# A change to a kernel

A Trainium2 kernel in raw Bass. Each change is traced through the code before it is run; then its result is given, and at the end why.

## The inputs

From the reference program:

~~~python
kernel_name = 'mk_decoder_postln_d1_seqx_r4_d3e54d'
~~~

The reference program's inputs, by name, type and shape:

~~~text
x: float32 [8, 256, 512]
ctx_2048: float32 [8, 256, 512]
L0_attn_Wi: float32 [512, 512]
L0_attn_Wf: float32 [512, 512]
L0_attn_Wg: float32 [512, 512]
L0_attn_w_norm: float32 [512]
L0_attn_Wo: float32 [512, 512]
L0_xattn_w: float32 [512]
L0_xattn_u: float32 [512]
L0_ffn_w_gate_up: float32 [2816, 512]
L0_ffn_w_down: float32 [512, 1408]
~~~

## The kernel

This version passes the check below. Parts that the changes do not touch are left out, as marked.

~~~python
import concourse.bass as bass
from concourse import mybir
from contextlib import ExitStack
F32 = mybir.dt.float32
F32R = mybir.dt.float32r
F16 = mybir.dt.float16
BF16 = mybir.dt.bfloat16
ALU = mybir.AluOpType
ACT = mybir.ActivationFunctionType
AX = mybir.AxisListType
P = 128
BATCHES, T, D, I = 8, 256, 512, 1408
DB = D // P
TB = T // P
IB = I // P
# ... lines 16 to 21 left out
CHUNKS = [(0, 512), (512, 512), (1024, I - 1024)]
NC = len(CHUNKS)
UP_LOADS = 2 * IB // 2
LOADS = UP_LOADS + DB
RING = 3
ROWS = 2 * IB + DB
SPREADS = (ROWS + 3) // 4
PROJ = 6
def decoder_layer(nc, xT, x, cT, wfT, wiT, wgT, w_norm, woT, w, u, w_gate_up, w_down, out):
    ctx = ExitStack()
    with ctx:
        def sb(name, shape, dt=F32):
            return ctx.enter_context(nc.sbuf_tensor(name, shape, dt))
        def sem(name):
            return ctx.enter_context(nc.semaphore(name))
        def wait(eng, s, value):
            if not isinstance(value, int) or value > 0:
                eng.wait_ge(s, value)
        def wait_apart(eng, s, value):
            eng.wait_ge(consts_ready, 1)
# ... lines 42 to 48 left out
        zero_bias = sb("zero_bias", [P, 1])
# ... lines 50 to 54 left out
        w_col = sb("w_col", [P, DB])
        u_col = sb("u_col", [P, DB])
        decay_col = sb("decay_col", [P, DB])
        past_bias = sb("past_bias", [P, DB])
        now_bias = sb("now_bias", [P, DB])
# ... lines 60 to 68 left out
        x_sb = sb("x_sb", [P, TB, D])
# ... lines 70 to 74 left out
        z1 = inp[:, :, :].rearrange("p (t a) c -> p t (a c)", t=TB)
        msq = sb("msq", [P, TB])
        rms = sb("rms", [P, TB])
# ... lines 78 to 114 left out
        proj_ps = ctx.enter_context(nc.psum_tensor("proj_ps", [P, 2, 512], F32))
        turn_ps = ctx.enter_context(nc.psum_tensor("turn_ps", [P, 1024], F32))
        slot_ps = ctx.enter_context(nc.psum_tensor("slot_ps", [P, 2, 1024], F32))
# ... lines 118 to 138 left out
        halves = list(staging)
        identity_zeroed = sem("identity_zeroed")
        identity_ready = sem("identity_ready")
        consts_ready = sem("consts_ready")
        cols_loaded = sem("cols_loaded")
# ... lines 144 to 146 left out
        ig_low = sem("ig_low")
        wo_low_ready = sem("wo_low_ready")
        biases_ready = sem("biases_ready")
        decay_col_ready = sem("decay_col_ready")
        row_loaded = [sem(f"row_loaded{r}") for r in range(RING)]
        row_max_ready = sem("row_max_ready")
        row_scale_ready = sem("row_scale_ready")
        row_inv_ready = sem("row_inv_ready")
        rows_rounded = sem("rows_rounded")
        rows_turned = sem("rows_turned")
        rows_kept = sem("rows_kept")
        scales_spread = sem("scales_spread")
        scales_kept = sem("scales_kept")
        xT_loaded = sem("xT_loaded")
        x_loaded = sem("x_loaded")
# ... lines 162 to 177 left out
        rms_ready = sem("rms_ready")
        wo_done = sem("wo_done")
        z1_ready = sem("z1_ready")
# ... lines 181 to 186 left out
        k_turned = sem("k_turned")
        e_past_ready = sem("e_past_ready")
        e_now_ready = sem("e_now_ready")
        ev_past_ready = sem("ev_past_ready")
# ... lines 191 to 201 left out
        y_ready = sem("y_ready")
# ... lines 203 to 311 left out
        def _(pe):
# ... lines 313 to 319 left out
            def project(b, k):
                m, half = k // 2, k % 2
                if k == 0:
                    pe.wait_ge(x_high_ready, b + 1)
                    pe.wait_ge(x_low_ready, b + 1)
                if isinstance(b, int) and b == 0:
                    pe.wait_ge(half_high, 2 * m + 2)
                    if m == 0:
                        pe.wait_ge(f_low, 2)
                    else:
                        pe.wait_ge(ig_low, 2 * m)
                if k < 2:
                    wait(pe, z1_ready, b * TB - TB + k + 1)
                else:
                    pe.wait_ge(proj_read, b * PROJ + k - 1)
                for j in range(2):
                    e = slice((half * 2 + j) * P, (half * 2 + j + 1) * P)
                    last = product(proj_ps[:, k % 2, j * T:(j + 1) * T],
                                   [(proj_high[:, m, d, e], proj_low[:, m, d, e],
                                     x_high[:, d, :], x_low[:, d, :]) for d in range(DB)])
                last.then_inc(proj_done, 1)
# ... lines 341 to 387 left out
            def mlp_up(b, par, t, chunks=range(NC)):
                n = b * TB + t
                for c in chunks:
                    at, width = CHUNKS[c]
# ... lines 392 to 394 left out
                    if c == 0:
                        if t == 0:
                            pe.wait_ge(xq_ready, b + 1)
                        if isinstance(n, int) and n == 0:
                            pe.wait_ge(rows_kept, LOADS)
                            pe.wait_ge(scales_kept, SPREADS)
                        wait(pe, hq_ready, n - 1)
                    elif c == 1:
                        wait(pe, down_read, n - 1)
                    else:
                        pe.wait_ge(mlp_read, n * NC + 1)
# ... lines 406 to 413 left out
            def turn_hidden(n, t, chunks):
                s = (t + 1 + NC) % 2
                pe.wait_ge(hid_rounded, n + 1)
                pe.wait_ge(mlp_read, chunks - 1)
# ... lines 418 to 422 left out
            def mlp_down(n, t, chunks):
                s = (t + NC) % 2
                pe.wait_ge(mlp_read, chunks)
                pe.wait_ge(hq_ready, n + 1)
                for i in range(IB):
                    last = nc.tensor.matmul(slot_ps[:, s, 0:D], hqT[:, i, :], w2q[:, i, :],
# ... lines 429 to 434 stand in the diff
                if q < UP_LOADS:
                    o = slot_16(q % 2, 2 * D).rearrange("p (d a o) -> p d a o", d=DB, a=2)
                    for a in range(2):
                        for d in range(DB):
# ... lines 439 to 441 left out
                else:
                    for i in range(IB):
                        last = nc.tensor.transpose(slot_16(q % 2, I)[:, i * P:(i + 1) * P],
                                                   low_halves(r[:, i * P:(i + 1) * P]),
# ... lines 446 to 463 stand in the diff
                    project(b + 2, 0)
                    project(b + 2, 1)
                if before:
                    turn_hidden(n - 1, 1, n * NC + NC)
                if stage1:
                    project(b + 2, 2)
# ... lines 470 to 481 stand in the diff
                    sum_squares(b + 2)
                    project_out(b + 2, 1)
                mlp_down(n, 0, n * NC + 2 * NC)
                if stage2:
# ... lines 486 to 492 stand in the diff
            turn_rows(1)
            project(0, 4)
            turn_rows(2)
            project(0, 5)
# ... lines 497 to 502 left out
            project(1, 0)
            turn_rows(7)
            project(1, 1)
            turn_keys(0)
            turn_rows(8)
            project(1, 2)
            turn_rows(9)
            project(1, 3)
            turn_rows(10)
            project(1, 4)
            turn_rows(11)
            project(1, 5)
            turn_rows(12)
            turn_values(0)
            turn_rows(13)
            project_out(1, 0)
            sum_squares(1)
# ... lines 520 to 527 stand in the diff
                iteration(b, 0)
                iteration(b + 1, 1)
            iteration(BATCHES - 2, 0, stage1=False)
            iteration(BATCHES - 1, 1, stage1=False, stage2=False)
            pe.wait_ge(down_read, TILES - 1)
            turn_hidden(TILES - 1, 1, TILES * NC)
            mlp_down(TILES - 1, 1, TILES * NC)
        @block.scalar
        def _(act):
            def read_projection(b, k):
                m = k // 2
                e = slice(k % 2 * 2, k % 2 * 2 + 2)
                act.wait_ge(proj_done, b * PROJ + k + 1)
                if m == 1:
                    wait(act, x1_ready, b * TB)
                if m == 2:
                    wait(act, sumsq_done, b)
# ... lines 545 to 549 left out
                else:
                    nc.scalar.activation(dst[:, e, :], src, ACT.Silu,
                                         bias=zero_bias[:, :]).then_inc(proj_read, 1)
            def split_x(b):
                act.wait_ge(xT_loaded, b * 16 + 16)
                wait(act, proj_done, b * PROJ)
                nc.scalar.activation(x_high[:, :, :], forget[:, :, :], ACT.Identity,
                                     bias=zero_bias[:, :]).then_inc(x_high_ready, 1)
            def split_states(b):
                act.wait_ge(xg_ready, b + 1)
                wait(act, wo_done, b * TB)
                nc.scalar.activation(xg_high[:, :, :], inp[:, :, :], ACT.Identity,
                                     bias=zero_bias[:, :]).then_inc(xg_high_ready, 1)
            def split_half(k):
                m, half = k
                act.wait_ge(half_loaded[k], 16)
                if m == OUT_PROJ:
                    act.wait_ge(cols_loaded, 48)
                    for j in range(2):
                        e = 2 * half + j
                        last = nc.scalar.activation(wo_high[:, e, :], staging[k][:, j, :],
                                                    ACT.Identity, bias=zero_bias[:, :],
                                                    scale=w_norm_col[:, e:e + 1])
                else:
                    last = nc.scalar.activation(proj_high[:, m, 2 * half:2 * half + 2, :],
                                                staging[k], ACT.Identity, bias=zero_bias[:, :])
                last.then_inc(half_high, 1)
            def square(b):
# ... lines 578 to 599 stand in the diff
                                     bias=zero_bias[:, :]).then_inc(ln_ready, 1)
                act.wait_ge(ln_ready, b + 1)
                nc.scalar.activation(rec[:, :, :], rec[:, :, :], ACT.Exp, bias=zero_bias[:, :],
                                     scale=-1.0).then_inc(rec_ready, 1)
            def read_inputs(b, par):
                act.wait_ge(xq_turned, b + 1)
# ... lines 606 to 614 stand in the diff
                                         scale=x2_scale[:, par, t:t + 1]).then_inc(silu_ready, 1)
            def round_hidden(n, t):
                act.wait_ge(hid_inv_ready, n + 1)
                nc.scalar.activation(hid_buf(t), hid_buf(t), ACT.Identity, bias=round_bias[:, :],
                                     scale=hid_inv[:, t:t + 1]).then_inc(hid_rounded, 1)
            def read_hidden(n, t):
                act.wait_ge(hq_turned, n + 1)
                wait(act, down_done, n)
                nc.scalar.activation(hqT[:, :, :].rearrange("p i t -> p (i t)"),
                                     slot_16((t + 1 + NC) % 2, I), ACT.Identity,
                                     bias=half_bias[:, :]).then_inc(hq_ready, 1)
            def keep_rows(q):
# ... lines 627 to 630 left out
                else:
                    o = (q - UP_LOADS) * P
                    dst = w2q[:, :, o:o + P]
                    src = slot_16(q % 2, I).rearrange("p (i o) -> p i o", i=IB)
                nc.scalar.activation(dst, src, ACT.Identity,
                                     bias=half_bias[:, :]).then_inc(rows_kept, 1)
            def keep_scales(k):
# ... lines 638 to 665 stand in the diff
                    read_projection(b + 2, 4)
# ... lines 667 to 688 stand in the diff
            read_projection(0, 1)
            split_half((OUT_PROJ, 0))
            split_half((OUT_PROJ, 1))
# ... lines 692 to 702 left out
            split_x(1)
            keep_rows(6)
# ... lines 705 to 718 stand in the diff
            keep_rows(11)
# ... lines 720 to 730 stand in the diff
                iteration(b, 0)
                iteration(b + 1, 1)
            iteration(BATCHES - 2, 0, stage1=False)
            iteration(BATCHES - 1, 1, stage1=False, stage2=False)
            round_hidden(TILES - 1, 1)
            read_hidden(TILES - 1, 1)
        @block.gpsimd
        def _(pool):
# ... lines 739 to 743 left out
            def split_half(k):
                m, half = k
                pool.wait_ge(half_high, 2 * m + half + 1)
                d = slice(2 * half, 2 * half + 2)
                nc.gpsimd.tensor_tensor(proj_low[:, m, d, :], staging[k],
                                        proj_high[:, m, d, :].bitcast(F32),
                                        ALU.subtract).then_inc(ig_low, 1)
            def sum_blocks(b):
                pool.wait_ge(sq_ready, b + 1)
                nc.gpsimd.tensor_tensor(sq[:, 0:2, :], sq[:, 0:2, :], sq[:, 2:4, :],
                                        ALU.add).then_inc(sq_pair_ready, 1)
                pool.wait_ge(sq_pair_ready, b + 1)
                nc.gpsimd.tensor_tensor(sq[:, 0, :], sq[:, 0, :], sq[:, 1, :],
                                        ALU.add).then_inc(sq_sum_ready, 1)
# ... lines 758 to 773 left out
            def denominator(b):
                pool.wait_ge(q_ready, b + 1)
                pool.wait_ge(e_now_ready, b + 1)
                nc.gpsimd.tensor_tensor(q_state[:, 0:DB * T], q_state[:, 0:DB * T], flat(e_now),
                                        ALU.add).then_inc(den_summed, 1)
                pool.wait_ge(den_summed, b + 1)
                nc.gpsimd.tensor_tensor(den[:, :, 0], ones[:, 0:DB], ones[:, 0:DB],
                                        ALU.mult).then_inc(den_ready, 1)
            def newton(b):
                pool.wait_ge(rec_ready, b + 1)
                nc.gpsimd.tensor_tensor(den, den, rec[:, :, :],
                                        ALU.mult).then_inc(newton_ready, 1)
            def rstd_2(b):
                pool.wait_ge(ve2_ready, b + 1)
                wait(pool, x2_ready, b * TB)
                nc.gpsimd.tensor_tensor(rstd2[:, :], ve2[:, :], minus_half[:, :],
                                        ALU.pow).then_inc(rstd2_ready, 1)
            def hidden(b, t, chunks=range(NC)):
                n = b * TB + t
                for c in chunks:
                    at, width = CHUNKS[c]
                    pool.wait_ge(silu_ready, n * NC + c + 1)
                    pool.wait_ge(mlp_read, n * NC + c + 1)
                    hid = hid_buf(t)[:, at:at + width]
                    nc.gpsimd.tensor_tensor(hid, hid, gate_buf[:, at:at + width],
                                            ALU.mult).then_inc(hid_ready, 1)
            def residual_3(n, par, t):
                pool.wait_ge(down_read, n + 1)
                nc.gpsimd.tensor_tensor(z3[:, t, :], z3[:, t, :], x2[:, par, t, :],
                                        ALU.add).then_inc(z3_ready, 1)
            def rstd_3(n, t):
                pool.wait_ge(ve3_ready, n + 1)
                wait(pool, y3_ready, n - 1)
# ... lines 807 to 824 stand in the diff
                    sum_blocks(b + 2)
# ... lines 826 to 832 stand in the diff
            nc.gpsimd.memset(ones[:, :], 1.0)
            nc.gpsimd.memset(minus_half[:, :], -0.5)
# ... lines 835 to 838 left out
            nc.gpsimd.memset(zero_bias[:, :], 0.0).then_inc(consts_ready, 1)
# ... lines 840 to 845 left out
            nc.gpsimd.wait_ge(identity_zeroed, 2)
# ... lines 847 to 854 stand in the diff
            rstd_1(0)
# ... lines 856 to 874 left out
        def _(dve):
            def split_half(k):
                m, half = k
                dve.wait_ge(half_high, 2 * m + half + 1)
                d = slice(2 * half, 2 * half + 2)
                if m == OUT_PROJ:
                    for j in range(2):
                        e = 2 * half + j
                        last = nc.vector.scalar_tensor_tensor(
                            wo_low[:, e, :], staging[k][:, j, :], w_norm_col[:, e:e + 1],
                            wo_high[:, e, :].bitcast(F32), ALU.mult, ALU.subtract)
                    last.then_inc(wo_low_ready, 1)
                else:
                    nc.vector.tensor_tensor(proj_low[:, m, d, :], staging[k],
                                            proj_high[:, m, d, :].bitcast(F32),
                                            ALU.subtract).then_inc(f_low, 1)
            def forget_gate(b):
# ... lines 892 to 902 stand in the diff
                nc.vector.tensor_tensor_scan(flat(inp), flat(forget), flat(inp), 0.0, ALU.mult,
                                             ALU.subtract).then_inc(h_ready, 1)
            def gating(b):
                dve.wait_ge(h_ready, b + 1)
                dve.wait_ge(proj_read, b * PROJ + 6)
                nc.vector.tensor_tensor(flat(inp), flat(inp), flat(gate),
                                        ALU.mult).then_inc(xg_ready, 1)
# ... lines 910 to 913 left out
            def mean_square(b):
                dve.wait_ge(sumsq_done, b + 1)
# ... lines 916 to 930 stand in the diff
                    last = nc.vector.bn_stats(stats1[:, t, :], z1[:, t, :])
# ... lines 932 to 937 left out
                wait(dve, rstd1_ready, b)
                nc.vector.tensor_scalar(ve1[:, :], mv1[:, :, 1], EPS, None,
                                        ALU.add).then_inc(ve1_ready, 1)
            def normalise_1(b):
                dve.wait_ge(rstd1_ready, b + 1)
                wait(dve, k_turned, b)
                if isinstance(b, int) and b == 0:
                    dve.wait_ge(ig_low, 4)
                for t in range(TB):
# ... lines 947 to 969 stand in the diff
                                        ALU.add).then_inc(num_summed, 1)
                dve.wait_ge(num_summed, b + 1)
                nc.vector.tensor_copy(num[:, :, 0:1], c_sb[:, :, 0:1]).then_inc(num_ready, 1)
            def divide(b):
                dve.wait_ge(rec_ready, b + 1)
# ... lines 975 to 988 stand in the diff
                last.then_inc(stats2_ready, 1)
                wait_apart(dve, stats2_ready, b + 1)
                for t in range(TB):
                    last = nc.vector.bn_aggr(mv2[:, t, :], stats2[:, t, :])
                last.then_inc(mv2_ready, 1)
                dve.wait_ge(mv2_ready, b + 1)
# ... lines 995 to 1007 stand in the diff
                dve.wait_ge(x2_max_ready, b + 1)
                wait(dve, silu_ready, (b - 1) * TB * NC)
                wait(dve, hid_inv_ready, (b - 1) * TB)
                nc.vector.tensor_scalar(x2_scale[:, par, :], x2_max[:, :], 1.0 / QMAX, QEPS,
# ... lines 1012 to 1017 stand in the diff
                                                   x2_inv[:, t:t + 1], ROUND, ALU.mult, ALU.add)
                last.then_inc(x2_rounded, 1)
            def scale_products(b, t, chunks=range(NC)):
                n = b * TB + t
                for c in chunks:
                    at, width = CHUNKS[c]
                    dve.wait_ge(mlp_done, n * NC + c + 1)
                    if c == 0:
                        if isinstance(n, int) and n == 0:
                            dve.wait_ge(scales_kept, SPREADS)
                        wait(dve, hid_ready, n * NC)
                        wait(dve, hq_turned, n - 1)
                    s = (t + c) % 2
                    nc.vector.tensor_tensor(gate_buf[:, at:at + width], slot_ps[:, s, 0:width],
                                            scale_rows[:, at:at + width],
                                            ALU.mult).then_inc(gate_scaled, 1)
                    nc.vector.tensor_tensor(hid_buf(t)[:, at:at + width],
# ... lines 1035 to 1045 stand in the diff
                dve.wait_ge(hid_raw_ready, n + 1)
                wait(dve, down_read, n - 1)
                nc.vector.tensor_scalar(hid_scale[:, t:t + 1], hid_raw[:, :], 1.0 / QMAX, QEPS,
                                        ALU.mult, ALU.max).then_inc(hid_scale_ready, 1)
                dve.wait_ge(hid_scale_ready, n + 1)
                nc.vector.reciprocal(hid_rec[:, :], hid_scale[:, t:t + 1]).then_inc(hid_rec_ready, 1)
                dve.wait_ge(hid_rec_ready, n + 1)
                wait(dve, hid_rounded, n - 1)
                nc.vector.tensor_scalar(hid_inv[:, t:t + 1], hid_rec[:, :],
                                        x2_scale[:, par, t:t + 1], None,
                                        ALU.mult).then_inc(hid_inv_ready, 1)
            def read_down(n, b, t):
                dve.wait_ge(down_done, n + 1)
                wait(dve, out_stored[t], b * 16)
                s = (t + NC) % 2
                nc.vector.scalar_tensor_tensor(z3[:, t, :], slot_ps[:, s, 0:D],
                                               hid_scale[:, t:t + 1], scale_rows[:, 2 * I:],
                                               ALU.mult, ALU.mult).then_inc(down_read, 1)
            def layer_norm_3(n, t):
# ... lines 1065 to 1069 left out
                wait(dve, rstd3_ready, n - 1)
                nc.vector.tensor_scalar(ve3[:, t:t + 1], mv3[:, t, 1:2], EPS, None,
                                        ALU.add).then_inc(ve3_ready, 1)
            def normalise_3(n, t):
                dve.wait_ge(rstd3_ready, n + 1)
                nc.vector.tensor_scalar(y3[:, t, :], z3[:, t, :], mv3[:, t, 0:1],
                                        rstd3[:, t:t + 1], ALU.subtract,
                                        ALU.mult).then_inc(y3_ready, 1)
            def round_rows(q):
# ... lines 1079 to 1089 left out
                nc.vector.tensor_scalar(row_scale[:, cols], row_max[:, cols], 1.0 / QMAX, QEPS,
                                        ALU.mult, ALU.max).then_inc(row_scale_ready, 1)
                dve.wait_ge(row_scale_ready, q + 1)
# ... lines 1093 to 1095 left out
                for a in range(n):
                    c = cols.start + a
# ... lines 1098 to 1187 stand in the diff
            iteration(0, 0, before=False)
            iteration(1, 1)
            with dve.Fori(2, BATCHES - 2, 2) as b:
                iteration(b, 0)
                iteration(b + 1, 1)
            iteration(BATCHES - 2, 0, stage1=False)
            iteration(BATCHES - 1, 1, stage1=False, stage2=False)
            hidden_scale(BATCHES - 1, 1, 1)
            layer_norm_3(TILES - 2, 0)
            normalise_3(TILES - 2, 0)
            read_down(TILES - 1, BATCHES - 1, 1)
            layer_norm_3(TILES - 1, 1)
# ... lines 1200 to 1238 left out
~~~

## The check

Each version is built for the chip and then run in the instruction-level simulator with its race detector on. The run must end, and the outputs must be finite and agree with the reference within bounds. A version can fail by a data race, a semaphore race, a deadlock, NaN or inf, wrong values, a read of memory that it has not written, or a refusal by the build. The simulator fills memory that was never written with NaN and refuses most reads of bytes that still belong to an earlier tile.

## Change 1, to the kernel above

~~~diff
--- before.py
+++ after.py
@@ -429,6 +429,8 @@
                                             start=(i == 0), stop=(i == IB - 1))
                 last.then_inc(down_done, 1)
             def turn_rows(q):
+                if q == 0:
+                    pe.wait_ge(identity_ready, 1)
                 pe.wait_ge(rows_rounded, q + 1)
                 wait(pe, rows_kept, q - 1)
                 r = ring[:, q % RING, :]
@@ -446,18 +448,21 @@
                                                    identity16[:, :])
                 last.then_inc(rows_turned, 1)
             def spread_scales(k):
-                s = (LOADS + k) % 2
-                pe.wait_ge(rows_kept, LOADS)
+                last_row = min(4 * k + 4, ROWS) - 1
+                pe.wait_ge(row_scale_ready,
+                           last_row // 2 + 1 if last_row < 2 * IB else last_row - IB + 1)
                 wait(pe, scales_kept, k - 1)
                 for j in range(min(4, ROWS - 4 * k)):
                     r = 4 * k + j
-                    last = nc.tensor.matmul(slot_ps[:, s, j * P:(j + 1) * P],
+                    last = nc.tensor.matmul(slot_ps[:, k % 2, 512 + j * P:512 + (j + 1) * P],
                                             row_scale[:, r:r + 1].to_broadcast([P, P]),
                                             identity[:, :], start=True, stop=True)
                 last.then_inc(scales_spread, 1)
             def iteration(b, par, stage1=True, stage2=True, before=True):
                 n = b * TB
-                mlp_up(b, par, 0)
+                mlp_up(b, par, 0, [0])
+                mlp_up(b, par, 0, [1])
+                mlp_up(b, par, 0, [2])
                 if stage2:
                     turn_keys(b + 1)
                 if stage1:
@@ -470,12 +475,14 @@
                 if before:
                     mlp_down(n - 1, 1, n * NC + NC)
                 if stage1:
-                    for k in range(3, PROJ):
-                        project(b + 2, k)
+                    project(b + 2, 3)
+                    project(b + 2, 4)
+                    project(b + 2, 5)
                 mlp_up(b, par, 1, [0])
                 if stage2:
                     turn_values(b + 1)
-                mlp_up(b, par, 1, [1, 2])
+                mlp_up(b, par, 1, [1])
+                mlp_up(b, par, 1, [2])
                 turn_hidden(n, 0, n * NC + 2 * NC)
                 if stage1:
                     project_out(b + 2, 0)
@@ -486,7 +493,6 @@
                     turn_inputs(b + 1)
             project(0, 0)
             project(0, 1)
-            pe.wait_ge(identity_ready, 1)
             project(0, 2)
             turn_rows(0)
             project(0, 3)
@@ -520,8 +526,8 @@
             project_out(1, 1)
             turn_rows(14)
             turn_inputs(0)
-            for k in range(SPREADS):
-                spread_scales(k)
+            for q in range(0, 7):
+                spread_scales(q)
             iteration(0, 0, before=False)
             iteration(1, 1)
             with pe.Fori(2, BATCHES - 2, 2) as b:
@@ -578,22 +584,27 @@
                 act.wait_ge(xg_ready, b + 1)
                 nc.scalar.activation(sq[:, :, :], inp[:, :, :], ACT.Square,
                                      bias=zero_bias[:, :]).then_inc(sq_ready, 1)
-            def exp_keys(b):
-                nc.scalar.preload_act_table_set("natural_log_exp_and_others")
+            def exp_past(b):
                 act.wait_ge(k_turned, b + 1)
                 wait(act, y_ready, b)
                 if isinstance(b, int) and b == 0:
                     act.wait_ge(ig_low, 4)
+                    act.wait_ge(biases_ready, 2)
                 for c in range(DB):
                     last = nc.scalar.activation(e_past[:, c, :], turn_feat[:, c, :], ACT.Exp,
                                                 bias=past_bias[:, c:c + 1])
                 last.then_inc(e_past_ready, 1)
+            def exp_now(b):
+                act.wait_ge(k_turned, b + 1)
+                wait(act, y_ready, b)
+                if isinstance(b, int) and b == 0:
+                    act.wait_ge(ig_low, 4)
+                    act.wait_ge(biases_ready, 2)
                 for c in range(DB):
                     last = nc.scalar.activation(e_now[:, c, :], turn_feat[:, c, :], ACT.Exp,
                                                 bias=now_bias[:, c:c + 1])
                 last.then_inc(e_now_ready, 1)
             def reciprocal(b):
-                nc.scalar.preload_act_table_set("natural_log_exp_and_others")
                 act.wait_ge(den_ready, b + 1)
                 act.wait_ge(ev_now_ready, b + 1)
                 nc.scalar.activation(rec[:, :, :], den[:, :, :], ACT.Ln,
@@ -606,9 +617,10 @@
                 wait(act, mlp_done, (b - 1) * TB * NC)
                 nc.scalar.activation(xqT[:, par, :, :], turn_16, ACT.Identity,
                                      bias=half_bias[:, :]).then_inc(xq_ready, 1)
-            def silu(b, par, t):
+            def silu(b, par, t, chunks=range(NC)):
                 n = b * TB + t
-                for c, (at, width) in enumerate(CHUNKS):
+                for c in chunks:
+                    at, width = CHUNKS[c]
                     act.wait_ge(gate_scaled, n * NC + c + 1)
                     g = gate_buf[:, at:at + width]
                     nc.scalar.activation(g, g, ACT.Silu, bias=zero_bias[:, :],
@@ -638,28 +650,42 @@
                 n = min(4, ROWS - 4 * k) * P
                 act.wait_ge(scales_spread, k + 1)
                 nc.scalar.activation(scale_rows[:, 4 * k * P:4 * k * P + n],
-                                     slot_ps[:, (LOADS + k) % 2, 0:n], ACT.Identity,
+                                     slot_ps[:, k % 2, 512:512 + n], ACT.Identity,
                                      bias=zero_bias[:, :]).then_inc(scales_kept, 1)
+            def decay():
+                act.wait_ge(cols_loaded, 48)
+                nc.scalar.activation(decay_col[:, :], w_col[:, :], ACT.Exp,
+                                     bias=zero_bias[:, :]).then_inc(decay_col_ready, 1)
+            def exp_tables():
+                nc.scalar.preload_act_table_set("natural_log_exp_and_others")
+            def silu_tables():
+                nc.scalar.preload_act_table_set("silu_and_others")
             def iteration(b, par, stage1=True, stage2=True, before=True):
+                n = b * TB
                 if stage1:
                     split_x(b + 2)
-                silu(b, par, 0)
+                silu(b, par, 0, [0])
+                silu(b, par, 0, [1])
+                silu(b, par, 0, [2])
                 if before:
-                    round_hidden(b * TB - 1, 1)
+                    round_hidden(n - 1, 1)
                 if stage2:
-                    exp_keys(b + 1)
-                silu_tables()
+                    exp_tables()
+                    exp_past(b + 1)
+                    exp_now(b + 1)
+                    silu_tables()
                 if stage1:
                     read_projection(b + 2, 0)
                     read_projection(b + 2, 1)
                 if before:
-                    read_hidden(b * TB - 1, 1)
+                    read_hidden(n - 1, 1)
                 if stage1:
                     read_projection(b + 2, 2)
-                round_hidden(b * TB, 0)
+                round_hidden(n, 0)
                 if stage1:
                     read_projection(b + 2, 3)
                 if stage2:
+                    exp_tables()
                     reciprocal(b + 1)
                     silu_tables()
                 if stage1:
@@ -667,22 +693,21 @@
                     read_projection(b + 2, 5)
                     split_states(b + 2)
                     square(b + 2)
-                silu(b, par, 1)
-                read_hidden(b * TB, 0)
+                silu(b, par, 1, [0])
+                silu(b, par, 1, [1])
+                silu(b, par, 1, [2])
+                read_hidden(n, 0)
                 if stage2:
                     read_inputs(b + 1, 1 - par)
-            def silu_tables():
-                nc.scalar.preload_act_table_set("silu_and_others")
             act.wait_ge(consts_ready, 1)
             split_x(0)
             split_half((0, 0))
             split_half((0, 1))
-            act.wait_ge(cols_loaded, 48)
-            nc.scalar.activation(decay_col[:, :], w_col[:, :], ACT.Exp,
-                                 bias=zero_bias[:, :]).then_inc(decay_col_ready, 1)
-            silu_tables()
+            exp_tables()
+            decay()
             split_half((1, 0))
             split_half((1, 1))
+            silu_tables()
             read_projection(0, 0)
             split_half((2, 0))
             split_half((2, 1))
@@ -705,14 +730,16 @@
             read_projection(1, 0)
             keep_rows(7)
             read_projection(1, 1)
-            act.wait_ge(biases_ready, 2)
-            exp_keys(0)
+            exp_tables()
+            exp_past(0)
+            exp_now(0)
             keep_rows(8)
             silu_tables()
             read_projection(1, 2)
             keep_rows(9)
             read_projection(1, 3)
             keep_rows(10)
+            exp_tables()
             reciprocal(0)
             silu_tables()
             read_projection(1, 4)
@@ -720,11 +747,11 @@
             read_projection(1, 5)
             split_states(1)
             square(1)
-            for q in range(12, LOADS):
+            for q in range(12, 15):
                 keep_rows(q)
             read_inputs(0, 0)
-            for k in range(SPREADS):
-                keep_scales(k)
+            for q in range(0, 7):
+                keep_scales(q)
             iteration(0, 0, before=False)
             iteration(1, 1)
             with act.Fori(2, BATCHES - 2, 2) as b:
@@ -807,18 +834,21 @@
                 nc.gpsimd.tensor_tensor(rstd3[:, t:t + 1], ve3[:, t:t + 1], minus_half[:, 0:1],
                                         ALU.pow).then_inc(rstd3_ready, 1)
             def iteration(b, par, stage1=True, stage2=True, before=True):
+                n = b * TB
                 if stage1:
                     split_x(b + 2)
-                hidden(b, 0)
+                hidden(b, 0, [0])
+                hidden(b, 0, [1])
+                hidden(b, 0, [2])
                 if before:
-                    residual_3(b * TB - 2, 1 - par, 0)
-                    rstd_3(b * TB - 2, 0)
+                    residual_3(n - 2, 1 - par, 0)
+                    rstd_3(n - 2, 0)
                 if stage2:
                     past_values(b + 1)
                     denominator(b + 1)
                 if before:
-                    residual_3(b * TB - 1, 1 - par, 1)
-                    rstd_3(b * TB - 1, 1)
+                    residual_3(n - 1, 1 - par, 1)
+                    rstd_3(n - 1, 1)
                 if stage2:
                     newton(b + 1)
                 if stage1:
@@ -826,7 +856,8 @@
                 hidden(b, 1, [0])
                 if stage2:
                     rstd_2(b + 1)
-                hidden(b, 1, [1, 2])
+                hidden(b, 1, [1])
+                hidden(b, 1, [2])
                 if stage1:
                     rms_scale(b + 2)
                     rstd_1(b + 2)
@@ -847,8 +878,10 @@
             nc.gpsimd.tensor_copy(identity16[:, :], identity[:, :]).then_inc(identity_ready, 1)
             pool.wait_ge(consts_ready, 1)
             split_x(0)
-            for k in halves[2:6]:
-                split_half(k)
+            split_half((1, 0))
+            split_half((1, 1))
+            split_half((2, 0))
+            split_half((2, 1))
             sum_blocks(0)
             rms_scale(0)
             split_x(1)
@@ -892,11 +925,12 @@
                 dve.wait_ge(proj_read, b * PROJ + 2)
                 nc.vector.tensor_scalar(flat(forget), flat(forget), 0.5, 0.5, ALU.mult,
                                         ALU.add).then_inc(forget_ready, 1)
-            def recurrence(b):
+            def weigh_inputs(b):
                 dve.wait_ge(forget_ready, b + 1)
                 dve.wait_ge(proj_read, b * PROJ + 4)
                 nc.vector.scalar_tensor_tensor(flat(inp), flat(forget), 1.0, flat(inp),
                                                ALU.subtract, ALU.mult).then_inc(inp_ready, 1)
+            def recurrence(b):
                 dve.wait_ge(inp_ready, b + 1)
                 nc.vector.memset(forget[:, :, 0:1], 0.0).then_inc(forget_cut, 1)
                 dve.wait_ge(forget_cut, b + 1)
@@ -916,15 +950,14 @@
                 wait(dve, rms_ready, b)
                 nc.vector.tensor_scalar(msq[:, :], sumsq_ps, 1.0 / D, EPS, ALU.mult,
                                         ALU.add).then_inc(msq_ready, 1)
-            def residual_1(b):
-                for t in range(TB):
-                    dve.wait_ge(wo_done, b * TB + t + 1)
-                    if t == 0:
-                        dve.wait_ge(rms_ready, b + 1)
-                        dve.wait_ge(x_loaded, b * 16 + 16)
-                    nc.vector.scalar_tensor_tensor(z1[:, t, :], proj_ps[:, t, :], rms[:, t:t + 1],
-                                                   x_sb[:, t, :], ALU.mult,
-                                                   ALU.add).then_inc(z1_ready, 1)
+            def residual_1(b, t):
+                dve.wait_ge(wo_done, b * TB + t + 1)
+                if t == 0:
+                    dve.wait_ge(rms_ready, b + 1)
+                    dve.wait_ge(x_loaded, b * 16 + 16)
+                nc.vector.scalar_tensor_tensor(z1[:, t, :], proj_ps[:, t, :], rms[:, t:t + 1],
+                                               x_sb[:, t, :], ALU.mult,
+                                               ALU.add).then_inc(z1_ready, 1)
             def layer_norm_1(b):
                 for t in range(TB):
                     dve.wait_ge(z1_ready, b * TB + t + 1)
@@ -947,23 +980,32 @@
                     nc.vector.tensor_scalar(x1[:, t, :], z1[:, t, :], mv1[:, t, 0:1],
                                             rstd1[:, t:t + 1], ALU.subtract,
                                             ALU.mult).then_inc(x1_ready, 1)
-            def states(b):
+            def now_values(b):
                 dve.wait_ge(e_now_ready, b + 1)
                 dve.wait_ge(c_loaded, b * 16 + 16)
                 wait(dve, xq_turned, b)
                 nc.vector.tensor_tensor(flat(num), flat(e_now), flat(c_sb),
                                         ALU.mult).then_inc(ev_now_ready, 1)
+            def sum_weights(b):
+                if isinstance(b, int) and b == 0:
+                    dve.wait_ge(decay_col_ready, 1)
                 dve.wait_ge(ev_past_ready, b + 1)
                 for c in range(DB):
                     last = nc.vector.tensor_tensor_scan(
                         e_past[:, c, :], decay_col[:, c:c + 1].to_broadcast([P, T]),
                         e_past[:, c, :], 0.0, ALU.mult, ALU.add)
                 last.then_inc(q_ready, 1)
+            def sum_values(b):
+                if isinstance(b, int) and b == 0:
+                    dve.wait_ge(decay_col_ready, 1)
+                    dve.wait_ge(consts_ready, 1)
+                dve.wait_ge(ev_past_ready, b + 1)
                 for c in range(DB):
                     last = nc.vector.tensor_tensor_scan(
                         ev_past[:, c, :], decay_col[:, c:c + 1].to_broadcast([P, T]),
                         ev_past[:, c, :], 0.0, ALU.mult, ALU.add)
                 last.then_inc(p_ready, 1)
+            def numerator(b):
                 dve.wait_ge(p_ready, b + 1)
                 dve.wait_ge(ev_now_ready, b + 1)
                 nc.vector.tensor_tensor(flat(num), p_state[:, 0:DB * T], flat(num),
@@ -975,14 +1017,16 @@
                 dve.wait_ge(num_ready, b + 1)
                 nc.vector.tensor_tensor(flat(num), flat(num), flat(rec),
                                         ALU.mult).then_inc(y0_ready, 1)
+            def refine(b):
                 dve.wait_ge(y0_ready, b + 1)
                 dve.wait_ge(newton_ready, b + 1)
                 nc.vector.scalar_tensor_tensor(flat(num), q_state[:, 0:DB * T], 2.0, flat(num), ALU.subtract,
                                                ALU.mult).then_inc(y_ready, 1)
-            def layer_norm_2(b):
+            def residual_2(b):
                 dve.wait_ge(y_turned, b + 1)
                 nc.vector.tensor_tensor(z2, x1[:, :, :], turn_tok,
                                         ALU.subtract).then_inc(z2_ready, 1)
+            def layer_norm_2(b):
                 dve.wait_ge(z2_ready, b + 1)
                 for t in range(TB):
                     last = nc.vector.bn_stats(stats2[:, t, :], z2[:, t, :])
@@ -995,13 +1039,14 @@
                 wait(dve, rstd2_ready, b)
                 nc.vector.tensor_scalar(ve2[:, :], mv2[:, :, 1], EPS, None,
                                         ALU.add).then_inc(ve2_ready, 1)
-            def quantise_2(b, par):
+            def normalise_2(b, par):
                 dve.wait_ge(rstd2_ready, b + 1)
                 wait(dve, z3_ready, (b - 1) * TB)
                 for t in range(TB):
                     nc.vector.tensor_scalar(x2[:, par, t, :], z2[:, t, :], mv2[:, t, 0:1],
                                             rstd2[:, t:t + 1], ALU.subtract,
                                             ALU.mult).then_inc(x2_ready, 1)
+            def scale_2(b, par):
                 dve.wait_ge(x2_ready, b * TB + TB)
                 nc.vector.tensor_reduce(x2_max[:, :], x2[:, par, :, :], AX.X, ALU.max,
                                         apply_absolute_value=True).then_inc(x2_max_ready, 1)
@@ -1012,6 +1057,7 @@
                                         ALU.mult, ALU.max).then_inc(x2_scale_ready, 1)
                 dve.wait_ge(x2_scale_ready, b + 1)
                 nc.vector.reciprocal(x2_inv[:, :], x2_scale[:, par, :]).then_inc(x2_inv_ready, 1)
+            def round_2(b, par):
                 dve.wait_ge(x2_inv_ready, b + 1)
                 for t in range(TB):
                     last = nc.vector.tensor_scalar(z2[:, t, :], x2[:, par, t, :],
@@ -1035,11 +1081,13 @@
                                             slot_ps[:, s, 512:512 + width],
                                             scale_rows[:, I + at:I + at + width],
                                             ALU.mult).then_inc(mlp_read, 1)
-            def hidden_scale(b, par, t):
+            def hidden_max(b, t):
                 n = b * TB + t
                 dve.wait_ge(hid_ready, n * NC + NC)
                 nc.vector.tensor_reduce(hid_max[:, :], hid_buf(t), AX.X, ALU.max,
                                         apply_absolute_value=True).then_inc(hid_max_ready, 1)
+            def hidden_scale(b, par, t):
+                n = b * TB + t
                 dve.wait_ge(hid_max_ready, n + 1)
                 nc.vector.tensor_scalar(hid_raw[:, :], hid_max[:, :], x2_scale[:, par, t:t + 1],
                                         None, ALU.mult).then_inc(hid_raw_ready, 1)
@@ -1098,90 +1146,113 @@
                     last = nc.vector.tensor_scalar(rows[:, a, :], rows[:, a, :],
                                                    row_inv[:, c:c + 1], ROUND, ALU.mult, ALU.add)
                 last.then_inc(rows_rounded, 1)
+            def biases():
+                dve.wait_ge(cols_loaded, 48)
+                nc.vector.tensor_scalar(past_bias[:, :], u_col[:, :], 0.0, -1.0, ALU.max,
+                                        ALU.mult).then_inc(biases_ready, 1)
+                nc.vector.tensor_scalar(now_bias[:, :], u_col[:, :], 0.0, None,
+                                        ALU.min).then_inc(biases_ready, 1)
             def iteration(b, par, stage1=True, stage2=True, before=True):
                 n = b * TB
                 scale_products(b, 0, [0])
                 if before:
+                    hidden_max(b - 1, 1)
                     hidden_scale(b - 1, 1 - par, 1)
-                scale_products(b, 0, [1, 2])
+                scale_products(b, 0, [1])
+                scale_products(b, 0, [2])
                 if before:
                     layer_norm_3(n - 2, 0)
+                hidden_max(b, 0)
                 hidden_scale(b, par, 0)
                 if before:
                     normalise_3(n - 2, 0)
                 if stage2:
-                    states(b + 1)
+                    now_values(b + 1)
+                    sum_weights(b + 1)
+                    sum_values(b + 1)
+                    numerator(b + 1)
                 if before:
                     read_down(n - 1, b - 1, 1)
                 if stage1:
                     forget_gate(b + 2)
+                    weigh_inputs(b + 2)
                     recurrence(b + 2)
                 if before:
                     layer_norm_3(n - 1, 1)
                 if stage2:
                     divide(b + 1)
+                    refine(b + 1)
                 if stage1:
                     gating(b + 2)
                 scale_products(b, 1, [0])
                 if stage1:
                     split_states(b + 2)
                 if stage2:
+                    residual_2(b + 1)
                     layer_norm_2(b + 1)
-                scale_products(b, 1, [1, 2])
+                scale_products(b, 1, [1])
+                scale_products(b, 1, [2])
                 if before:
                     normalise_3(n - 1, 1)
                 if stage1:
                     mean_square(b + 2)
                 if stage2:
-                    quantise_2(b + 1, 1 - par)
-                if stage1:
-                    residual_1(b + 2)
+                    normalise_2(b + 1, 1 - par)
+                    scale_2(b + 1, 1 - par)
+                    round_2(b + 1, 1 - par)
+                if stage1:
+                    residual_1(b + 2, 0)
+                    residual_1(b + 2, 1)
                     layer_norm_1(b + 2)
                 read_down(n, b, 0)
                 if stage1:
                     normalise_1(b + 2)
             split_half((0, 0))
             split_half((0, 1))
-            dve.wait_ge(cols_loaded, 48)
-            nc.vector.tensor_scalar(past_bias[:, :], u_col[:, :], 0.0, -1.0, ALU.max,
-                                    ALU.mult).then_inc(biases_ready, 1)
-            nc.vector.tensor_scalar(now_bias[:, :], u_col[:, :], 0.0, None,
-                                    ALU.min).then_inc(biases_ready, 1)
-            for q in range(3):
+            biases()
+            for q in range(0, 3):
                 round_rows(q)
             split_half((OUT_PROJ, 0))
             split_half((OUT_PROJ, 1))
             round_rows(3)
             forget_gate(0)
+            weigh_inputs(0)
             recurrence(0)
             round_rows(4)
             gating(0)
             split_states(0)
             round_rows(5)
             mean_square(0)
-            residual_1(0)
+            residual_1(0, 0)
+            residual_1(0, 1)
             layer_norm_1(0)
             normalise_1(0)
-            round_rows(6)
-            round_rows(7)
-            round_rows(8)
-            dve.wait_ge(decay_col_ready, 1)
-            dve.wait_ge(consts_ready, 1)
-            states(0)
-            round_rows(9)
-            round_rows(10)
+            for q in range(6, 9):
+                round_rows(q)
+            now_values(0)
+            sum_weights(0)
+            sum_values(0)
+            numerator(0)
+            for q in range(9, 11):
+                round_rows(q)
             forget_gate(1)
+            weigh_inputs(1)
             recurrence(1)
             divide(0)
-            round_rows(11)
-            round_rows(12)
+            refine(0)
+            for q in range(11, 13):
+                round_rows(q)
             gating(1)
             split_states(1)
+            residual_2(0)
             layer_norm_2(0)
             round_rows(13)
             mean_square(1)
-            quantise_2(0, 0)
-            residual_1(1)
+            normalise_2(0, 0)
+            scale_2(0, 0)
+            round_2(0, 0)
+            residual_1(1, 0)
+            residual_1(1, 1)
             layer_norm_1(1)
             normalise_1(1)
             round_rows(14)
~~~

### Trace

1. Hunks in order.
   - PE `turn_rows`: `identity_ready` wait moves in for q == 0, and the wait before `project(0, 2)` goes.
   - PE `spread_scales`: the wait on `rows_kept` becomes one on `row_scale_ready`; the target moves from `slot_ps[:, (LOADS + k) % 2, 0:512]` to `slot_ps[:, k % 2, 512:1024]`.
   - PE `iteration`: `mlp_up` and `project` loops unrolled. Prologue: `range(0, 7)`.
   - ACT: `exp_keys` split into `exp_past` and `exp_now`, with the `biases_ready` wait inside; table preloads moved to `exp_tables` and `silu_tables`.
   - ACT: `silu` takes chunks; `keep_scales` reads the new place; `decay` becomes a function.
   - Pool: calls unrolled, `n` introduced.
   - DVE: `recurrence`, `residual_1`, `states`, `divide`, `layer_norm_2`, `quantise_2` and `hidden_scale` split; the `decay_col_ready` and `consts_ready` waits move inside.

2. Constants. I = 1408, IB = 11, DB = 4. UP_LOADS = 11, LOADS = 15, ROWS = 26, SPREADS = 29 // 4 = 7. So `range(0, 7)` equals `range(SPREADS)`, and `range(12, 15)` equals `range(12, LOADS)`.

3. `identity_ready`. Which PE instruction first needs the identity? In the prologue `project(0, 0)` to `project(0, 2)` precede `turn_rows(0)`; the printed operands of `project` are `proj_high`, `proj_low`, `x_high` and `x_low`. `turn_rows(0)` then waits for `identity_ready` before its transposes, and every later user follows on the same queue. Closed.

4. The count in `spread_scales`. `round_rows(q)` increments `row_scale_ready` once and its chain waits for q + 1. Two rows per load hold for r < 22: k = 0 has last_row 3, wait 2, so loads 0 and 1, rows 0 to 3. For k = 5, last_row is 23, in load 12; the wait is 23 - 11 + 1 = 13. For k = 6, last_row is 25, and the wait is 15. The scales are therefore written before the matmul reads them.

5. What did the removed wait protect? The old line was `pe.wait_ge(rows_kept, LOADS)`: all fifteen `keep_rows` reads of `slot_ps` finished before any spread wrote it. The new lines hold only `row_scale_ready` and `wait(pe, scales_kept, k - 1)`. For k = 0 and k = 1 the latter values are -1 and 0, and the `wait` helper emits nothing for them.

6. Where do the row transposes land? For q < 11, `slot_16(q % 2, 2 * D)` takes 1024 elements of 16 bits, 2048 bytes, one bank. For q >= 11, `slot_16(q % 2, I)` takes 1408 elements, 2816 bytes. A slot is 1024 fp32, 4096 bytes, two banks. The definition of `slot_16` is left out, but 1408 elements at a 4-byte step would be 5632 bytes and not fit in a slot, so they are dense. Any 2816-byte run in a 4096-byte slot covers at least 768 bytes of the upper bank; from the slot's start it covers fp32 columns 512 to 703. The new spread target 512 to 1023 is that whole upper bank. So the new columns avoid the up-projection loads, but not the four down-projection loads 11 to 14.

7. Trace the end of the PE prologue. `turn_rows(13)` writes slot 1. `turn_rows(14)` waits for `rows_rounded` 15 and `rows_kept` 13, so reads 0 to 12 are done, then writes slot 0. `turn_inputs(0)` follows; its body is left out. Then `spread_scales(0)` waits for `row_scale_ready` 2, long met, and writes slot 0, columns 512 to 1023.
   On ACT, `keep_rows(14)` reads `slot_16(0, I)`, which `turn_rows(14)` has only just filled. Its `rows_kept` increment to 15 is awaited by PE only in `mlp_up` for n == 0, after all spreads. `spread_scales(0)` thus overwrites columns 512 to 703 with nothing ordering it after that read.

8. Does `spread_scales(1)` fare better? It writes slot 1, columns 512 to 1023. `keep_rows(13)` reads slot 1, and PE has waited only for `rows_kept` 13, which excludes it. The `row_scale_ready` wait is 7 // 2 + 1 = 4. Unordered as well. `spread_scales(2)` waits for `scales_kept` 1; `keep_scales(0)` follows `keep_rows(14)` on ACT's in-order queue, so from there the order exists.

9. Could `turn_inputs(0)` restore the order? `round_2(0, 0)` on DVE stands before `round_rows(14)`, so its data are ready before `turn_rows(14)` runs. On ACT, `read_inputs(0, 0)` comes after `keep_rows(14)` and waits for `xq_turned`, which `turn_inputs` presumably raises; nothing printed flows from `keep_rows(13)` or `keep_rows(14)` back to PE before the spread. Its hidden lines are not guessed at.

10. The consequence in hardware terms: the Trainium skill's PSUM page says a TensorE write and a ScalarE read of one bank and quadrant at once raise a collision, and that the engines need a semaphore between them. Here even the same bytes overlap. Timing could also corrupt `w2q`, giving wrong values, but the missing order is there on every schedule.

11. Remaining places, ACT. `exp_past(0)` waits for `biases_ready` 2 before reading `past_bias`; `exp_now(0)` repeats it. `exp_tables()` precedes `decay`, the exp pair and `reciprocal`, and `silu_tables()` stands before `read_projection(0, 0)` and `read_projection(1, 2)`. `keep_scales(k)` reads `slot_ps[:, k % 2, 512:512 + n]`, matching the new writer; k = 6 has two rows, n = 256, both sides.

12. Remaining places, DVE. `sum_weights(0)` and `sum_values(0)` wait for `decay_col_ready` 1 before `decay_col` is read. `decay` on ACT needs only `cols_loaded`, so no cycle forms. `refine` waits for `y0_ready`; `hidden_scale` for `hid_max_ready`; `round_2` for `x2_inv_ready`: each split keeps its guard. `weigh_inputs` raises `inp_ready` and `recurrence` waits for it. The call order is the old one.

13. Remaining places, Pool: the unrolled `split_half` calls give m = 1 and m = 2, as `halves[2:6]` would if `staging` is in half order; that line is left out. `n - 2` and `n - 1` equal the old expressions.

14. Weighing: the splits and moved waits hold. The certain fault is in `spread_scales(0)` and `spread_scales(1)`, which write the upper banks of the slots while `keep_rows(14)` and `keep_rows(13)` may still read them. Deadlock is not suggested, and wrong values would rank behind the detector's finding. The forecast is a data race in PSUM between PE and ACT, reported in the prologue.

Verdict before the run: it fails with a data race (chance of passing: 5 in 100).

### Result

The version failed with a data race.

~~~text
PsumBankConflict: PSUM bank conflict (core 0): Activation READ(slot_ps) and the earlier PE WRITE(slot_ps) both use PSUM bank 5, partitions 0-31, and nothing orders them: the earlier instruction is PE instruction #497 and engine Activation is only synchronized with PE instructions through #488.
Prior Instruction I-752 :  PE Matmult wait:S[row_scale_ready]>=2 out=[dt.float32@slot_ps_set+512:[[2048, 128], [1, 128]]] in=[dt.float32@identity_set:[[128, 128], [1, 128]], dt.float32@row_scale_set:[[26, 128], [0, 128]]] start_tensor_calc=True stop_tensor_calc=True tile_size=(128, 128) tile_position=(0, 0) 
Current Instruction I-2556 : ACT Activation wait:S[rows_turned]>=15 out=[dt.bfloat16@w2q_set+384:[[5632, 128], [512, 11], [1, 128]]] in=[dt.float16@slot_ps_set:[[4096, 128], [1, 1408]], dt.float32@half_bias_set:[[1, 128], [1, 1]], 1, 0] func=ActivationFunctionType.Identity  update:S[rows_kept]++1
~~~

## Trying a fix

Steps 5 to 8 found this. The prior PE matmul, `row_scale_ready` >= 2 at `slot_ps` + 512, is `spread_scales(0)`; the ACT read behind `rows_turned` >= 15, 1408 fp16 elements from `slot_ps`, is `keep_rows(14)`. The removed wait on `rows_kept` must return, covering slot 1 too.

~~~diff
--- before.py
+++ after.py
@@ -449,4 +449,5 @@
                 last.then_inc(rows_turned, 1)
             def spread_scales(k):
+                pe.wait_ge(rows_kept, LOADS)
                 last_row = min(4 * k + 4, ROWS) - 1
                 pe.wait_ge(row_scale_ready,
~~~

With `rows_kept` at 15, `keep_rows(13)` and `keep_rows(14)` have finished before any spread writes. `keep_rows` waits for no spread, and the earlier kernel waited at this same place, so no cycle should arise. The new columns, the slot parity and the `row_scale_ready` counts stay, and `scales_kept` orders each reuse. The remaining risk is a second fault in the moved waits or splits that the early stop hid; those traced as sound. Chance of passing: 90 in 100.

The patched version deadlocked.

~~~text
DeadlockException: Deadlock detected!
simulate(): machine quiescent with 7 timeline(s) still parked — deadlock:
  The program has branches, so an instruction said to be still to come may never run.
  Core 0: DVE is stuck at I-4641 (TensorScalarPtr, kernel.py:1093): hid_max_ready (Sem190) is 15 and must be >= 16. Everything found on this core that adds to it has run; DVE I-4600 (TensorReduce, kernel.py:1088) is the last in program order.
  Core 0: PE is stuck at I-2417 (EventSemaphore, just before kernel.py:419): hid_rounded (Sem195) is 15 and must be >= 16. ACT I-3021 (Activation, kernel.py:631) would add 1, but ACT is stuck at it.
  Core 0: SP is stuck at I-166 (DMACopy, kernel.py:268): y3_ready (Sem205) is 14 and must be >= 15. DVE I-4659 (TensorScalarPtr, kernel.py:1124) would add 1, but comes 11 instructions after I-4641, where DVE is stuck; 1 more instruction would add to it.
[cut]
~~~

### A second try, on top of the first

The bank conflict is gone; the run now reaches the end of the program and shows a second fault that the first one hid. DVE is parked in `hidden_scale` with `hid_max_ready` at 15, needing 16. The change moved the reduce that raises it into `hidden_max`. The iterations call `hidden_max(b, 0)` eight times and `hidden_max(b - 1, 1)` seven times, which makes 15. After the last iteration the printed tail calls only `hidden_scale(BATCHES - 1, 1, 1)`, for n = 15, without the new half. PE, waiting for `hid_rounded` 16, hangs on ACT's last rounding; SP's `y3_ready` 15 comes later on DVE than the stuck instruction. The message is cut after three of seven timelines. The tail must call `hidden_max(BATCHES - 1, 1)` first; lowering the wait would leave the last tile's maximum uncomputed. The other split functions have both halves called at every printed place.

~~~diff
--- before.py
+++ after.py
@@ -1265,4 +1265,5 @@
             iteration(BATCHES - 2, 0, stage1=False)
             iteration(BATCHES - 1, 1, stage1=False, stage2=False)
+            hidden_max(BATCHES - 1, 1)
             hidden_scale(BATCHES - 1, 1, 1)
             layer_norm_3(TILES - 2, 0)
~~~

The added call waits for `hid_ready` 48, which Pool reaches in the last iteration, then raises `hid_max_ready` to 16. `hidden_scale` for the previous tile precedes it on DVE and has waited for its own read of `hid_max`, so the rewrite is ordered. That frees ACT, PE and the later DVE work. The risk left is a fault in the last tile or in a left-out line; the order now matches the kernel that passed. Chance of passing: 95 in 100.

The patched version passed the check.

The last run confirms the second cause; the run of the first patch already showed that the bank conflict was gone. That run did not reach the end of the program, as the second try has it: DVE parked in its tail, before the last tile was done. The first try's "`keep_rows` waits for no spread" rests partly on left-out lines of `keep_rows`; the first message shows only its wait on `rows_turned`, and the later runs showed no such cycle. The patched version passed and was not run on a chip. Both patches cure their fault. `rows_kept` at 15 implies every row scale, so the new `row_scale_ready` wait adds no order: that part of the change is given up, while the new columns stay. The first try relied on the trace with "those traced as sound", but one split had lost its tail call.

## Why change 1 failed

Before the change, `pe.wait_ge(rows_kept, LOADS)` protected the slots. A wait on an operand's producer need not order the readers of the destination. By the message and the Trainium skill's PSUM page, engines sharing a bank and quadrant need a semaphore. The second rule: the work of every half of a split function must still run for each old call; where a dropped half raises a counted semaphore, the wait for that count starves.

A chip could meet the first fault too (not run): the same bytes can be overwritten before or during the read, and that page describes a collision error with wrong reads.

The trace in hindsight. Step 7 decided it, with the bank arithmetic of step 6; the message confirms the pair and that `slot_16` is dense from the slot's start, which step 6 had to infer. The pair in step 8 is not named by the message.

Step 12 is false in "The call order is the old one"; its "each split keeps its guard" is true of the waits, but it misses the `hidden_max` call that the final `hidden_scale(BATCHES - 1, 1, 1)` depends on. Step 14's "the splits and moved waits hold" falls as to the splits, not the moved waits, and its "Deadlock is not suggested" falls too: the first try's run showed that hang.

Steps 9 and 13 touched left-out lines; the result settles that `turn_inputs` restores no order for `keep_rows(14)`.

To carry over. When a wait is swapped for one on the operand's producer, list which readers of the destination bank the old wait protected, counting bytes across the bank edge. When a function is split, check every call, the tail after the loops included.
